# A change to a kernel

A Trainium2 kernel in Tile. Each change is traced through the code before it is run; then its result is given, and at the end why.

## The inputs

From the reference program:

~~~python
kernel_name = 'mk_adj_resnorm_d2_adj_512_050c91'
_drawn_inputs = setup_inputs
def setup_inputs(seed: int = 0):
    np.random.seed(seed)
    _w = jnp.asarray
    def _rec_inputs():
        import jax
        import jax.numpy as jnp
        _gk = jax.random.key(seed)
        x = -0.0002928 + 1 * jax.random.normal(jax.random.fold_in(_gk, 1), (3327, 512), jnp.float32)
        _a = jax.random.bernoulli(jax.random.fold_in(_gk, 2), 0.00961827, (3327, 3327))
        _af = _a.astype(jnp.float32)
        adj = _af
        return x, adj
    x, adj = _rec_inputs()
    def _L0_gnn_setup():
        import jax, jax.numpy as jnp
        import numpy as np
        N = 8192
        D = 512
        L = 2
        NEG_SLOPE = 0.01
        def _gat_layer(x, W, adj):
            proj = x @ W
            Wh, Ws = jnp.split(proj, 2, axis=-1)
            scores = Wh @ Ws.T
            a = jax.nn.softmax(scores, axis=-1) * adj
            out = a @ Wh
            out = out + x
            return jax.nn.leaky_relu(out, NEG_SLOPE)
        key = jax.random.key(seed)
        k1, k2, k3 = jax.random.split(key, 3)
        inputs = jax.random.normal(k1, (N, D), dtype=jnp.float32)
        adj = jax.random.randint(k2, (N, N), 0, 2).astype(jnp.float32)
        W_stack = jax.random.normal(k3, (L, D, 2 * D), dtype=jnp.float32) * (1.0 / np.sqrt(D))
        return {'inputs': inputs, 'adj': adj, 'W_stack': W_stack}
    _L0_gnn_all = _L0_gnn_setup()
    _L0_gnn_in = {k: v for k, v in _L0_gnn_all.items() if k in ('W_stack', )}
    del _L0_gnn_all
    def _L1_gnn_setup():
        import jax, jax.numpy as jnp
        import numpy as np
        def _bin_sign(v):
            return jnp.sign(v)
        def _bin_sign_z(v):
            return jnp.maximum(jnp.sign(v), 0.0)
        key = jax.random.key(seed)
        k1, k2, k3 = jax.random.split(key, 3)
        N, D_IN, D_OUT = (8192, 512, 512)
        x = jax.random.normal(k1, (N, D_IN), dtype=jnp.float32)
        support = jax.random.uniform(k2, (N, N), dtype=jnp.float32)
        weight = jax.random.normal(k3, (D_OUT, D_IN), dtype=jnp.float32)
        return {'x': x, 'support': support, 'weight': weight}
    _L1_gnn_all = _L1_gnn_setup()
    _L1_gnn_in = {k: v for k, v in _L1_gnn_all.items() if k in ('weight', )}
    del _L1_gnn_all
    return {
        "x": x,
        "adj": adj,
        "L0_gnn_W_stack": _L0_gnn_in["W_stack"],
        "L1_gnn_weight": _L1_gnn_in["weight"],
    }
def setup_inputs(seed=0):
    import zlib
    import numpy as np
    out = dict(_drawn_inputs(seed))
    spreads = {}
    factors = {}
    for name, (base, spread) in spreads.items():
        noise = np.random.default_rng([zlib.crc32(name.encode()), seed]).standard_normal(out[name].shape)
        drawn = base * np.exp(spread * noise) if base else spread * noise
        out[name] = jnp.asarray(drawn.astype(out[name].dtype))
    for name, factor in factors.items():
        out[name] = (out[name] * factor).astype(out[name].dtype)
    return out
~~~

## The kernel

This version passes the check below. Parts that the changes do not touch are left out, as marked.

~~~python
from contextlib import ExitStack
import concourse.bass as bass
import concourse.tile as tile
from concourse import mybir
from concourse.bass import ts
from concourse.masks import make_identity
from concourse._compat import with_exitstack
F32 = mybir.dt.float32
F16 = mybir.dt.float16
F8 = mybir.dt.float8e4
BF16 = mybir.dt.bfloat16
I32 = mybir.dt.int32
AF = mybir.ActivationFunctionType
ALU = mybir.AluOpType
AX = mybir.AxisListType
PSUM = bass.MemoryType.PSUM
P = 128
CT = 4
CW = CT * P
B = 32
HW = CW // 2
NEG_SLOPE = 0.01
EPS = 1e-5
FAR = -1e30
# ... lines 25 to 47 left out
):
    nc = tc.nc
    N, D = x.shape
    L = w_stack.shape[0]
    KD = D // P
    HD = D // 2
    NT = -(-N // P)
    NC = -(-NT // CT)
    NQ = NT // 2
# ... lines 57 to 61 left out
    def halves_of(c):
        return [g for g in (2 * c, 2 * c + 1) if g < NQ]
    def half_tiles(g):
        return (2 * g, 2 * g + 1)
    def half_cols(g):
        return g * HW, min(HW, N - g * HW)
    keep = ctx.enter_context(tc.tile_pool(name="keep", bufs=1))
    ring = ctx.enter_context(tc.tile_pool(name="ring", bufs=2))
    ops = ctx.enter_context(tc.tile_pool(name="ops", bufs=2))
    small = ctx.enter_context(tc.tile_pool(name="small", bufs=4))
    ps_ch = ctx.enter_context(tc.tile_pool(name="ps_ch", bufs=3, space=PSUM))
    ps_acc = ctx.enter_context(tc.tile_pool(name="ps_acc", bufs=4, space=PSUM))
    ps_tr = ctx.enter_context(tc.tile_pool(name="ps_tr", bufs=1, space=PSUM))
    LOOK = 2 * NQ + 4
    SBUFS = LOOK + 5
    def slot(shape, dtype, name):
        return ring.tile(shape, dtype, tag="s", bufs=SBUFS, name=name)
    ident = keep.tile([P, P], F32, name="ident")
    make_identity(nc, ident)
# ... lines 81 to 85 left out
    cnt = keep.tile([P, NQ * NQ], F16, name="cnt")
    nc.vector.memset(cnt, 0.0)
    deg = keep.tile([P, NQ, HW], F8, name="deg")
    nc.gpsimd.memset(deg, 0.0)
    dull = keep.tile([P, 2 * HW], F8, name="dull")
    pad = P - rows(NT - 1)
    there = keep.tile([P, 2], F32, name="there")
    nc.vector.reduce_sum(there[:, 0:1], ident[:, : P - pad], axis=AX.X)
    nc.vector.tensor_scalar(there[:, 1:2], there[:, 0:1], -1.0, -FAR, ALU.add, ALU.mult)
    wh = [keep.tile([P, 3, HD], F32, name=f"wh{q}") for q in range(NQ)]
# ... lines 96 to 98 left out
    adj_d = tc.dram_tile([NQ, P, NQ, 2, HW], F8, name="adj_d")
    xs_d = [tc.dram_tile([NQ, P, 7, 2, P], F32, name=f"xs_d{l}") for l in range(L)]
    xq_d = [tc.dram_tile([NQ // 2, 2, P, 13, P], F32, name=f"xq_d{l}") for l in range(L)]
    ws_d = [tc.dram_tile([NQ, P, 4, HD], F32, name=f"ws_d{l}") for l in range(L)]
    gs_d = [
        [tc.dram_tile([P, 7, 2, len(halves_of(c)) * P], F32, name=f"gs_d{l}_{c}")
         for c in range(NC)] for l in range(L)
    ]
    ge_d = [
        [tc.dram_tile([P, 5, 2, len(halves_of(c)) * P], F32, name=f"ge_d{l}_{c}")
         for c in range(NC)] for l in range(L)
    ]
    def load_rows(eng, dst, src, r):
        cut = r - r % 16
        engines = eng if isinstance(eng, tuple) else (eng,)
# ... lines 114 to 117 left out
    def load_laid(eng, dst, src, n):
        full = n // B
        cut = (n - full * B) // 16 * 16
        for a in range(P // B):
            if full:
                eng.dma_start(
                    out=dst[ts(a, B), :full],
                    in_=src[: full * B, ts(a, P)].rearrange("(r v) f -> v r f", v=B),
                )
            for lo, hi in ((0, cut), (cut, n - full * B)):
                if lo < hi:
                    eng.dma_start(
                        out=dst[a * B + lo : a * B + hi, full],
                        in_=src[full * B + lo : full * B + hi, ts(a, P)],
                    )
    def w_rows_of(l, h, k):
        return w_stack[l, :, ts(h, D)].rearrange("(p k) n -> k p n", k=KD)[k]
    def copy_out(n, dst, src):
        if n % 2:
            nc.scalar.copy(dst, src)
# ... lines 138 to 140 left out
    def seven(lane, name, multiply, c11, c12, c21, c22):
        pool, tag = lane
        bank, held = {}, {}
        def product(i, b, start):
            if start:
                bank[b] = pool.tile([P, HW], F32, tag=tag, name=f"p{b}_{name}")
            multiply(i, bank[b], start)
        def copied(i, b):
            if not held:
                two = slot([P, 2, HW], F32, f"h0_{name}"), slot([P, 2, HW], F32, f"h1_{name}")
                held.update(zip(("p1", "p5", "u2", "u3"), (t[:, e] for t in two for e in (0, 1))))
            nc.scalar.copy(held[i], bank[b])
        def add(to, a, b):
            nc.vector.tensor_tensor(to, a, b, ALU.add)
        return [
            lambda: (product(1, "Z", True), copied("p1", "Z")),
            lambda: (product(2, "X", True), add(c11, bank["X"], held["p1"])),
            lambda: (product(6, "Z", False), copied("u2", "Z")),
            lambda: (product(5, "Y", True), copied("p5", "Y")),
            lambda: (product(7, "Z", False), copied("u3", "Z"),
                     add(c22, held["p5"], held["u3"])),
            lambda: (product(3, "Y", False), add(c12, bank["Y"], held["u2"])),
            lambda: (product(4, "Z", False), nc.scalar.copy(c21, bank["Z"])),
# ... lines 164 to 166 left out
    def left_sums(a11, a12, a21, a22, s1, s2, s3, s4, eng=nc.vector, between=lambda: None):
        eng.tensor_tensor(s1, a21, a22, ALU.add)
        eng.tensor_tensor(s2, s1, a11, ALU.subtract)
        between()
        eng.tensor_tensor(s3, a11, a21, ALU.subtract)
        eng.tensor_tensor(s4, a12, s2, ALU.subtract)
    def right_sums(b11, b12, b21, b22, t1, t2, t3, t4):
        nc.vector.tensor_tensor(t1, b12, b11, ALU.subtract)
        nc.vector.tensor_tensor(t2, b22, t1, ALU.subtract)
        nc.vector.tensor_tensor(t3, b22, b12, ALU.subtract)
        nc.vector.tensor_tensor(t4, b21, t2, ALU.subtract)
    def weave(*lists):
        at = [
            ((i + 0.5) / len(part), n, do)
            for n, part in enumerate(lists) for i, do in enumerate(part)
# ... lines 182 to 187 stand in the diff
        nc.vector.transpose(
            xT[:, :, ts(a, P)].rearrange("p k (r v) -> p r k v", v=B),
            xt.rearrange("p r (u k) -> p r k u", u=B),
        )
    def key_sums(l, q, a, xT, between=lambda: None):
        j1, j2 = ts(2 * a, P), ts(2 * a + 1, P)
        s12 = slot([P, 2, 2, P], F32, f"s12_{l}_{q}")
        s34 = slot([P, 2, 2, P], F32, f"s34_{l}_{q}")
        of = {
            A11: xT[:, 0:2, j1], A12: xT[:, 2:4, j1], A21: xT[:, 0:2, j2],
            A22: xT[:, 2:4, j2], S1: s12[:, 0], S2: s12[:, 1], S3: s34[:, 0],
            S4: s34[:, 1], "s12": s12, "s34": s34,
        }
# ... lines 201 to 204 left out
    def quad_sums(l, i, pair0, pair1):
        of = (pair0, pair1)
        staged = [
            ops.tile([P, 14, P], F32, tag="xs", name=f"xq{e}_{l}_{i}") for e in range(2)
        ]
        held = [slot([P, 4, P], F32, f"xh{e}_{l}_{i}") for e in range(2)]
        at = {n: held[n // 4][:, n % 4] for n in range(6)}
        for e in range(2):
# ... lines 213 to 222 stand in the diff
            nc.scalar.copy(staged[e][:, n], src)
        def first():
            sub(at["x3"], x_(A22, 1, 0), x_(A22, 0, 0))
            sub(at["x22"], x_(S1, 0, 1), at["x3"])
            sub(at["x5"], x_(A12, 1, 1), x_(A12, 0, 1))
            add(at["x9"], x_(S1, 0, 1), at["x5"])
        def second():
            add(at["x25"], x_(A22, 1, 0), at["x22"])
            add(at["x1"], x_(A12, 1, 1), x_(A21, 1, 1))
            sub(at[0], x_(S3, 0, 0), x_(S4, 0, 0))
            add(at["x13"], at["x9"], at[0])
        def third():
            sub(at["x6"], x_(S4, 0, 1), at[0])
            sub(at[1], x_(A11, 0, 1), x_(A11, 1, 1))
            sub(at["x20"], at["x9"], at[1])
            sub(at["x7"], at[1], at["x13"])
        def fourth():
            sub(at["x18"], x_(S4, 1, 0), at["x7"])
            add(at[2], x_(S1, 0, 0), at["x9"])
            add(at["x19"], x_(S3, 0, 0), at[2])
            sub(at[3], x_(S3, 0, 0), at["x9"])
        def fifth():
            add(at["x23"], x_(A21, 0, 1), at[3])
            sub(at["x12"], at["x23"], x_(A21, 1, 1))
            sub(at["x11"], x_(A11, 1, 0), at["x23"])
            sub(at[4], at[3], x_(S1, 1, 0))
        def sixth():
            add(at["x16"], x_(S1, 0, 0), at[4])
            one(0, 10, x_(S2, 1, 0))
            whole(0, 11, of[1][S3])
            nc.gpsimd.dma_start(out=xq_d[l][i, 0], in_=staged[0][:, :13])
        def seventh():
            sub(at[5], x_(S3, 1, 1), at["x22"])
            sub(at["x17"], at[5], x_(S4, 1, 1))
            whole(1, 7, of[1][A12])
            whole(1, 9, of[1][S1])
# ... lines 259 to 262 left out
    def query_sums(l, c, gs, b12):
        w = len(halves_of(c)) * P
        two = [slot([P, 2, w], F32, f"ge{j}_{l}_{c}") for j in range(5)]
        at = {r: two[n // 2][:, n % 2] for n, r in enumerate(EXTRA)}
        def sub(r, a, b):
            nc.vector.tensor_tensor(at[r], a, b, ALU.subtract)
# ... lines 269 to 271 left out
        def first():
            sub(23, gs[B11][:, 0], gs[T3][:, 1])
            sub(22, gs[B21][:, 1], gs[T4][:, 0])
            sub(2, gs[T3][:, 1], b12[:, 0])
            sub(5, at[22], gs[B22][:, 1])
            sub(3, at[22], gs[T3][:, 0])
            store(0, 4)
        def second():
            sub(7, gs[B22][:, 0], gs[T1][:, 1])
            sub(13, at[7], gs[B21][:, 0])
            sub(21, at[23], gs[T4][:, 1])
            sub(20, at[7], gs[B11][:, 1])
            sub(9, at[21], at[13])
# ... lines 285 to 290 left out
    def transpose_w(l, h, k, lane):
        pool, tag = lane
        pt = pool.tile([P, D], F32, tag=tag, name=f"pwT_{l}_{h}_{k}")
        for d in range(KD):
            nc.tensor.transpose(pt[:, ts(d, P)], w_rows[l, h, d][:, ts(k, P)], ident)
        wT[l, h, k] = slot([P, D], F32, f"wTs_{l}_{h}_{k}")
        nc.scalar.copy(wT[l, h, k], pt)
    def load_w_laid(l, h, t):
        wt = w_laid[l, h, t] = slot([P, KD, P], F32, f"wl{h}_{l}_{t}")
        for a in range(P // B):
            nc.sync.dma_start(
                out=wt[ts(a, B)],
                in_=w_stack[l, ts(t, P), h * D + a * P : h * D + (a + 1) * P].rearrange(
# ... lines 304 to 306 left out
    def turn_w(l, h, t):
# ... lines 308 to 311 left out
        for k in range(KD):
            nc.vector.transpose(
                wT[l, h, k].rearrange("p (r c) -> p r c", c=P)[:, :, ts(t, B)],
                wt[:, :, ts(k, B)],
            )
    def sums_w(l):
        wsum_of[l] = ops.tile([P, 4, 2, HD], F32, tag="gb", bufs=1, name=f"wsum_{l}")
        def part(k, half):
# ... lines 320 to 322 left out
            for to, x1, x2 in ((t1, b12, b11), (t2, b22, t1)) if half == 0 else (
                (t3, b22, b12), (t4, b21, t2)
            ):
                nc.vector.tensor_tensor(to, x1, x2, ALU.subtract)
        return [lambda k=k, half=half: part(k, half) for half in range(2) for k in range(2)]
    def product_m(l, lane):
        pm = {}
        def one(d, k):
# ... lines 331 to 333 left out
            nc.tensor.matmul(
                pm[d], wT[l, 0, k][:, ts(d, P)], wT[l, 1, k], start=(k == 0), stop=(k == KD - 1)
# ... lines 336 to 339 left out
    def project(l, pre):
        src = x if l == 0 else x1_d
        xTs, rows_of = {}, {}
        def load_x(c):
            rows_of[c] = []
            for t in tiles_of(c):
# ... lines 346 to 349 left out
                else:
                    xt = slot([P, P // B, P], F32, f"xr_{l}_{t}")
                    if rows(t) < P:
                        nc.gpsimd.memset(xt[:, rows(t) // B :], 0.0)
                    load_laid(nc.sync, xt, some, rows(t))
                rows_of[c].append(xt)
        def transpose_first(lane):
            pool, tag = lane
            xTs[0] = pre.tile([P, KD, CW], F32, tag="xT", bufs=2, name=f"xT_{l}_0")
            pts = [pool.tile([P, CW], F32, tag=tag, name=f"pxt_{l}_{k}") for k in range(KD)]
            xts = [t.rearrange("r (p k) -> r k p", k=KD) for t in rows_of[0]]
            for a in range(CT):
                for k in range(KD):
                    nc.tensor.transpose(pts[k][:, ts(a, P)], xts[a][:, k], ident)
            for k in range(KD):
                copy_out(k, xTs[0][:, k], pts[k])
        def transpose_x(c, a):
            if a == 0:
                xTs[c] = pre.tile([P, KD, CW], F32, tag="xT", bufs=2, name=f"xT_{l}_{c}")
# ... lines 369 to 373 left out
        wa = pre.tile([P, KD, D], F32, tag="wa", bufs=1, name=f"wa_{l}")
# ... lines 375 to 388 left out
        m = pre.tile([P, KD, D], F32, tag="m", bufs=1, name=f"m_{l}")
        if l == 0:
            m_of[l] = [m[:, 0:2], m[:, 2:4]]
        msum = pre.tile([P, 4, 2, HD], F32, tag="msum", bufs=1, name=f"msum_{l}")
# ... lines 393 to 397 left out
        def keys(c, a, between=lambda: None):
# ... lines 399 to 402 left out
            to = xs_d[l][q]
            for raw in (A11, A12, A22):
                nc.gpsimd.dma_start(out=to[:, raw], in_=of[raw])
            nc.gpsimd.dma_start(out=to[:, S1 : S2 + 1], in_=of["s12"])
            nc.gpsimd.dma_start(out=to[:, S3 : S4 + 1], in_=of["s34"])
            return of
        def project_values(c, a, lane, between=lambda: None):
# ... lines 410 to 413 left out
            def multiply(i, bank, start):
                for k in range(2):
                    nc.tensor.matmul(
                        bank, of[LEFT[i]][:, k], wr[RIGHT[i]][:, k],
# ... lines 418 to 430 left out
        def queries(c, lanes):
            xT = xTs[c]
            if len(halves_of(c)) == 1:
                two = [slot([P, 2, 2, P], F32, f"gt{e}_{l}_{c}") for e in range(2)]
                lo, hi = (slot([P, 2, HW], F32, f"gsp_{l}_{c}_{e}") for e in range(2))
                gs = {B11: lo[:, :, :P], B21: hi[:, :, :P], B22: hi[:, :, P:]}
                gs.update(zip((T1, T2, T3, T4), (t[:, e] for t in two for e in range(2))))
            else:
                gs = {i: slot([P, 2, HW], F32, f"gsp_{l}_{c}_{i}") for i in range(7)}
# ... lines 440 to 442 left out
            if len(halves_of(c)) == 1:
                def one(e):
                    pg = ps_ch.tile([P, HW], F32, tag="ch", name=f"pg_{l}_{c}_{e}")
                    for k in range(KD):
                        nc.tensor.matmul(
                            pg, m[:, k, ts(e, P)], xT[:, k, :HW],
# ... lines 449 to 457 left out
            b12 = slot([P, 2, HW], F32, f"b12_{l}_{c}")
            lo, hi = xT[:, 0:2], xT[:, 2:4]
            xr = {B11: lo[:, :, :HW], B21: hi[:, :, :HW], B22: hi[:, :, HW:]}
            for i in (T1, T2, T3, T4):
                xr[i] = slot([P, 2, HW], F32, f"xt_{l}_{c}_{i}")
            def sums():
                right_sums(xr[B11], lo[:, :, HW:], *(xr[i] for i in (B21, B22, T1, T2, T3, T4)))
            def multiply(et):
                def go(i, bank, start):
                    for k in range(2):
                        nc.tensor.matmul(
                            bank, ml[LEFT[i]][:, k, ts(et, P)], xr[RIGHT[i]][:, k],
# ... lines 470 to 483 left out
        def sums_m():
            of = left(*m_of[l])
            left_sums(
                *(of[i] for i in (A11, A12, A21, A22, S1, S2, S3, S4)),
                eng=nc.gpsimd if l else nc.vector,
            )
            if l > 0:
                for e in range(2):
                    nc.scalar.copy(m[:, 2 * e : 2 * e + 2], m_of[l][e])
# ... lines 493 to 520 left out
        for c in range(NC):
            turns = []
            if c + 1 < NC:
# ... lines 524 to 530 left out
                turns += [part.pop(0) for part in pairs_of[c + 1]]
# ... lines 532 to 538 left out
            else:
# ... lines 540 to 543 left out
                rest.append(pairs.pop())
                quad = []
                if c in QUADS[l]:
                    quad = quad_sums(l, c, of_pair[2 * c], of_pair[2 * c + 1])
                weave(one + two, pairs, turns, quad)
# ... lines 549 to 551 left out
    def binary_weight(k, wt):
# ... lines 553 to 555 left out
        nc.vector.scalar_tensor_tensor(sg, wt, 0.0, neg, ALU.is_gt, ALU.subtract)
        bw.append(sg)
    def attention(l, att):
        last = l == L - 1
        steps = [(g, q) for g in range(NQ) for q in range(NQ)]
        ahead = [(c, q, s) for c in range(NC) for q in range(NQ) for s in range(2)]
        sc, top, total, off, adj, acc, gs, xs, ch = ({} for _ in range(9))
# ... lines 563 to 568 stand in the diff
            if c % 2 and i < 5:
                return gb[:, i, :, : len(halves_of(c)) * P]
            return ga[:, i, :, : len(halves_of(c)) * P]
        def query_extra(c, j):
            return (ga if c % 2 else gb)[:, j, :, : len(halves_of(c)) * P]
        def load_gs(c, i, n=1):
            for i in range(i, i + n):
# ... lines 576 to 589 left out
        def product(c, q, bank, a, b, start):
            if start:
                w = len(halves_of(c)) * P
                ch[bank] = ps_ch.tile([P, w], F32, tag="ch", name=f"p{bank}_{l}_{c}_{q}")
            for k in range(2):
                nc.tensor.matmul(
                    ch[bank], xs[c, q, a][:, k], query(c, b)[:, k],
                    start=(start and k == 0), stop=(k == 1), skip_group_check=True,
                )
        def quad_scores(c, i):
            mine = halves_of(c)
            w = len(mine) * P
            for q in (2 * i, 2 * i + 1):
                for g in mine:
                    sc[g, q] = slot([P, 2, HW], F32, f"s_{l}_{g}_{q}")
            lo, hi = mine[0], mine[-1]
            at = {}
            for e in range(4):
# ... lines 608 to 616 stand in the diff
                (23, 12, 1, 4, 7, 6, 18, 17, 14, 22, 25, 21, 19, 5, 2, 16, 9, 20, 13, 15, 0),
                "PPPPPPPPQQQQQQQRRRRST",
            ))
            def one(r):
                b = begins.get(r) or joins[r]
                if r in begins:
                    bank[b] = ps_ch.tile([P, w], F32, tag="ch", name=f"p{b}_{l}_{c}_{i}")
                if r in QUERY:
                    kind, k = QUERY[r]
                    right = query(c, kind)[:, k]
                else:
                    n = EXTRA.index(r)
                    right = query_extra(c, n // 2)[:, n % 2]
                nc.tensor.matmul(
                    bank[b], xs[c, i, f"x{r}"], right, start=r in begins, stop=True,
# ... lines 632 to 672 stand in the diff
                place_ = (4.75, 5.35, 5.75, 6.35)[n]
                got.append((place_, lambda g=g, q=q: maximum(g, q)))
            for at_, do in got:
                k = int(at_ // 1)
                early.setdefault(v + k, []).append((at_ - k, do))
        def maximum(i, q):
            t = sc[i, q]
            if q == NQ - 1 and pad:
# ... lines 681 to 683 left out
            if q == 1:
                top[i] = att.tile([P, 2, HW], F32, tag=f"top{i % 2}", bufs=1,
# ... lines 686 to 689 left out
        def scores(c, q, s):
# ... lines 691 to 695 left out
            if s == 0:
                for i in mine:
                    sc[i, q] = slot([P, 2, HW], F32, f"s_{l}_{i}_{q}")
            w = len(mine) * P
            lo, hi = sc[mine[0], q][:, :, :w], sc[mine[-1], q][:, :, HW - w :]
            c11, c21, c12, c22 = lo[:, 0], lo[:, 1], hi[:, 0], hi[:, 1]
            def copied(name, bank):
                ch[name] = att.tile([P, w], F32, tag=name, bufs=1, name=f"{name}_{l}_{c}_{q}")
                nc.scalar.copy(ch[name], ch[bank])
            def z1():
                product(c, q, "Z", A11, B11, True)
                copied("p1", "Z")
            def x2():
                product(c, q, "X", A12, B21, True)
            def add11():
                nc.vector.tensor_tensor(c11, ch["X"], ch["p1"], ALU.add)
            def z6():
                product(c, q, "Z", S2, T2, False)
                copied("u2", "Z")
            def y5():
                product(c, q, "Y", S1, T1, True)
# ... lines 717 to 725 stand in the diff
                nc.vector.tensor_tensor(c12, ch["Y"], ch["u2"], ALU.add)
            def z4():
                product(c, q, "Z", A22, T4, False)
                nc.scalar.copy(c21, ch["Z"])
            if s == 1:
                after.append((-0.05, lambda: maximum(mine[0], q)))
                if q == NQ - 1:
                    after.extend(column_max(mine[0]))
                    for i in mine[1:]:
                        for n, (_, do) in zip((2, 2, 3, 4), column_max(i)):
                            early.setdefault(v + n, []).append((0.68, do))
# ... lines 737 to 741 left out
        def column_max(g):
            w = HW // B
            part = small.tile([P, w], F32, tag="mxq", bufs=1, name=f"mxq_{l}_{g}")
            quad = small.tile([P, P // B, w], F32, tag="mx4", bufs=1, name=f"mx4_{l}_{g}")
            whole = small.tile([P, w], F32, tag="mx", bufs=1, name=f"mx_{l}_{g}")
            t = top[g]
            def fold():
                nc.vector.tensor_tensor(t[:, 0], t[:, 0], t[:, 1], ALU.max)
            def turn():
                nc.vector.transpose(t[:, 1], t[:, 0])
                nc.vector.reduce_max(
                    part, t[:, 1].rearrange("p (r u) -> p r u", u=B), axis=AX.X
# ... lines 754 to 774 stand in the diff
            at = att.tile([P, 2, HW], F32, tag="adj", bufs=4, name=f"adj_{l}_{g}_{q}")
            adj[g, q] = at
            def some(j, m, w=HW):
                k = j * N + i0
                if k + m * N <= N * N:
                    return adjT.rearrange("j i -> (j i)")[k : k + m * N].rearrange(
                        "(j i) -> j i", i=N
# ... lines 782 to 789 left out
                return
            nc.sync.dma_start(out=at[:, 0], in_=some(j1, P))
            cut = r - r % 16
            nc.sync.dma_start(out=at[:cut, 1], in_=some(j2, cut))
            nc.sync.dma_start(out=at[cut : r - 1, 1], in_=some(j2 + cut, r - 1 - cut))
            nc.sync.dma_start(out=at[r - 1 : r, 1, :n], in_=some(j2 + r - 1, 1, n))
# ... lines 796 to 804 stand in the diff
                nc.scalar.activation(total[g], sc[g, q], AF.Exp)
            nc.scalar.activation(sc[g, q], sc[g, q], AF.Exp)
        def running(g, q):
            if q > 0:
                nc.vector.tensor_tensor(total[g], total[g], sc[g, q], ALU.add)
        def masked(g, q):
            s = sc[g, q]
            nc.vector.tensor_tensor(s, s, adj[g, q], ALU.mult)
            sums(g, q, s)
        def narrow(g, q):
            t = adj[g, q, "b"] = att.tile(
                [P, 2, HW], F8, tag="adj_b", bufs=2, name=f"ab_{l}_{g}_{q}"
            )
            nc.scalar.copy(t, adj[g, q], saturate=False)
# ... lines 819 to 823 left out
        def exact(g, q):
            at = adj.pop((g, q))
            i = g * NQ + q
# ... lines 827 to 831 left out
        def sums(g, q, s):
            t = att.tile([P, 3, P], F32, tag="as", bufs=3, name=f"as_{l}_{g}_{q}")
            a11, a21, a12, a22 = s[:, 0, :P], s[:, 0, P:], s[:, 1, :P], s[:, 1, P:]
            s2, s3, s4 = (t[:, i] for i in range(3))
            nc.gpsimd.tensor_tensor(s3, a11, a21, ALU.subtract)
            nc.gpsimd.tensor_tensor(a21, a21, a22, ALU.add)
            nc.gpsimd.tensor_tensor(s2, a21, a11, ALU.subtract)
            nc.gpsimd.tensor_tensor(s4, a12, s2, ALU.subtract)
            asum[g, q] = a11, a12, s2, s3, a21, s4, a22
        def load_ws(g, q):
            t = att.tile([P, 4, HD], F32, tag="ws", bufs=WS, name=f"ws_{l}_{g}_{q}")
            nc.sync.dma_start(out=t, in_=ws_d[l][q])
            ws[g, q] = t
        def values(g, q):
# ... lines 846 to 855 left out
            def one(i):
                nc.tensor.matmul(
                    acc[g][i // 2][:, i % 2], a[i], b[i],
                    start=(q == 0 and i % 2 == 0), stop=(q == NQ - 1), skip_group_check=True,
                )
            got = [((i + 0.5) / 7, lambda i=i: one(i)) for i in range(7)]
            if q == NQ - 1:
                got += [
# ... lines 864 to 866 left out
            return got
        def take_out(g, i):
            def s(name):
                out_[name] = att.tile([P, HD], F32, tag=f"o{name}", bufs=1,
# ... lines 871 to 877 left out
            if i == 1:
                nc.scalar.copy(s("p1"), acc[g][0][:, 0])
                nc.vector.tensor_tensor(lo[:, :HD], acc[g][0][:, 1], out_["p1"], ALU.add)
            elif i == 3:
                nc.vector.tensor_tensor(s("u2"), acc[g][1][:, 0], out_["p1"], ALU.add)
                nc.vector.tensor_tensor(s("u3"), acc[g][1][:, 1], out_["u2"], ALU.add)
            elif i == 5:
                c12 = lo[:, HD:]
                nc.vector.tensor_tensor(c12, acc[g][2][:, 0], out_["u2"], ALU.add)
                nc.vector.tensor_tensor(hi[:, HD:], acc[g][2][:, 0], out_["u3"], ALU.add)
                nc.vector.tensor_tensor(c12, acc[g][2][:, 1], c12, ALU.add)
            elif i == 6:
                nc.vector.tensor_tensor(hi[:, :HD], acc[g][3][:, 0], out_["u3"], ALU.add)
# ... lines 891 to 897 stand in the diff
            held = {}
            def norm():
                for i in range(2):
                    nc.tensor.transpose(pz[:, i], sm[:, ts(i, P)], ident)
                nc.vector.reduce_sum(rz, pz, axis=AX.X)
                nc.vector.reciprocal(rz, rz)
            def fetch(i):
                t = mine[i]
                span = slice(t * P, t * P + rows(t))
                for name, src in (("xres", x1_d), ("x0", x)) if last else (("xres", x),):
                    xr = ring.tile([P, D], F32, tag="xr", name=f"{name}_{l}_{t}")
                    load_rows(nc.sync, xr, src[span, :], rows(t))
                    held[i, name] = xr
            def residual(i):
# ... lines 912 to 914 left out
                nc.vector.scalar_tensor_tensor(
                    hh[:r], hh[:r], rz[:r, i : i + 1], held[i, "xres"][:r], ALU.mult, ALU.add
# ... lines 917 to 923 left out
            def sign(i):
# ... lines 925 to 929 left out
                top_ = att.tile([P, HD], F16, tag="op1", bufs=1, name=f"ba_{t}")
# ... lines 931 to 933 left out
                if g < SOON:
                    to = att.tile([P, HD], F16, tag="ou2", bufs=1, name=f"pk_{t}")
                else:
                    to = packed(t)
                nc.vector.scalar_tensor_tensor(
                    to[:r], hh[:r, :HD], mv[:r, t, 0:1], top_[:r], ALU.is_gt, ALU.add
                )
                if g < SOON:
                    nc.gpsimd.dma_start(out=pk_d[:, t], in_=to)
            fetch(0)
            wait = [lambda: None] if g == NQ - 2 else []
# ... lines 945 to 950 left out
            ] if g < NQ - 1 else [
# ... lines 952 to 954 left out
        if last:
            wts = {}
            def load_weight(k):
                wts[k] = ring.tile([P, D], F32, tag="h", name=f"wT_{k}")
                nc.sync.dma_start(out=wts[k], in_=weightT[ts(k, P), :])
# ... lines 960 to 962 left out
            for n, do in enumerate(checks):
                early.setdefault(NQ * SOON + 2 + n, []).append((0.66, do))
            n0, n1 = len(ahead) - LOOK + 1, len(steps)
            some = part(0, 0, SOON) + part(0, SOON, EARLY)
            for n, e in enumerate(some):
                at = n * (n1 - n0) / len(some)
                early.setdefault(n0 + int(at), []).append(
                    (0.15 + 0.75 * (at - int(at)), lambda e=e: aggregate(*e))
                )
            early.setdefault(n1 - 2, []).append((0.9, lambda: constants(0, NT - 2)))
            for n in range(3):
                early.setdefault(n1 - 4 + n, []).append((0.95, lambda n=n: load_h(n)))
        else:
            end = len(ahead) - LOOK
            parts = []
            for i in range(2 * KD):
                h, t = divmod(i, KD)
                early[end - 22 + 2 * i] = [(0.9, lambda h=h, t=t: load_w_laid(l + 1, h, t))]
                early.setdefault(end - 6 + i, []).append(
# ... lines 982 to 990 left out
            for i, do in enumerate(product_m(l + 1, ch_lane)):
                early.setdefault(end + 3 + i * n // (KD * KD), []).append(
                    (0.3 + 0.4 * (i % 2), do)
                )
            early.setdefault(end + 7, []).append((0.6, lambda: parts.extend(sums_w(l + 1))))
            def turn_first(a):
                if a == 0:
                    x_first[l + 1] = ops.tile(
                        [P, KD, CW], F32, tag="ga", bufs=1, name=f"xT_{l + 1}_0"
                    )
                turn_x(x_first[l + 1], a, laid.pop(0))
            def load_first(a):
                laid.append(slot([P, P // B, P], F32, f"xr_{l + 1}_{a}"))
                load_laid(nc.sync, laid[-1], x1_d[ts(a, P), :], P)
# ... lines 1005 to 1007 left out
            for a in range(CT):
                early.setdefault(n - 9 + a, []).append((0.9, lambda a=a: load_first(a)))
                early.setdefault(n - 4 + a // 2, []).append((0.45, lambda a=a: turn_first(a)))
            for a in range(CT // 2):
                early.setdefault(n - 2, []).append((0.6 + a / 10, lambda a=a: keys_of_first(a)))
            for i in range(4):
                early.setdefault(end + 7 + i, []).append((0.65, lambda: parts.pop(0)()))
        first = NQ * (NQ - 3) - 4
        mine = [i for i, e in enumerate(steps) if e[1] % L == l]
        late = [i for i in mine if i >= first][::-1]
        alone = list(range(11 - LOOK, -2, 2))
        room = [i for i, e in enumerate(steps[:first]) if e[1] % L != l and 3 <= e[1] < 10]
# ... lines 1020 to 1024 left out
        later, after = [], []
        for v in range(-LOOK - 4, len(steps)):
# ... lines 1027 to 1039 left out
            c, i = divmod(u, 2 * NQ)
            if 0 <= c < NC - 1 and 20 <= i < 25:
                load_gs(c + 1, i - 20)
            if 0 < c < NC and i == 0:
                load_gs(c, 5, 2)
            if 0 <= c < NC and 1 <= i < 6:
                load_ge(c, i - 1)
            work, after = after, []
# ... lines 1048 to 1056 stand in the diff
                    (0.6, lambda: narrow(*of)), (0.61, lambda: degrees(*of)),
                    (0.62, lambda: exact(*of)),
                ]
                after.append((0.5, lambda of=of: keep_blocks(*of)))
            if later:
                work += [(0.7, later.pop(0))]
            if 0 <= u < len(ahead):
                work += scores(*ahead[u])
            if v >= 0:
                work += values(*steps[v])
            work += early.get(v, [])
            for _, do in sorted(work, key=lambda e: e[0]):
                do()
            if v >= 0 and steps[v][1] == NQ - 1:
# ... lines 1071 to 1077 left out
        some = part(1, 0, EARLY) + part(2, 0, EARLY)
# ... lines 1079 to 1082 left out
        finale(att)
    JL = 4
    NS = -(-NQ // JL)
    SOON = NQ - 3
    EARLY = NQ - 1
# ... lines 1088 to 1090 left out
    def load_products(v):
        n = v - NQ * SOON - NQ
# ... lines 1093 to 1104 left out
        n = v - NQ * (NQ - 2) - 5
        if 0 <= n < NS:
            load_aggregate(0, n)
        n = v - NQ * NQ + 3 * NS
        if 0 <= n < 3 * NS:
            load_aggregate(1 + n // NS, n % NS)
    def part(g, lo, hi):
        return [(g, p, a, e) for p in range(lo, hi) for a in range(2) for e in range(2)]
    def load_aggregate(g, s):
        n = min(JL, NQ - s * JL)
        t = slot([P, JL, 2, HW], F8, f"ahl_{g}_{s}")
# ... lines 1116 to 1118 left out
    def aggregate(g, p, a, e):
        if (p, a, e) == (0, 0, 0):
            pool, tag = tr_lane if g == 3 else ch_lane
            po[g] = pool.tile([P, 2, HW], F32, tag=tag, name=f"agg_{g}")
        nc.tensor.matmul(
            po[g][:, e], packed(2 * p + a)[:, ts(e, P)], ah[g, p][:, a],
            start=(p, a, e) == (0, 0, 0), stop=(p, a) == (NQ - 1, 1), skip_group_check=True,
        )
    r_of, h_of, pw, out_of, late = {}, {}, {}, {}, {}
    def constants(lo, hi):
        if lo == 0:
            late["nmr"] = small.tile([P, NT], F32, tag="nmr", bufs=1, name="nmr")
            late["near"] = small.tile([P, 1], F32, tag="near", bufs=1, name="near")
# ... lines 1132 to 1147 left out
    def checks_of():
        def exact_all():
            late["bad"] = small.tile([P, 2], F32, tag="bad", bufs=1, name="bad")
            nc.vector.reduce_max(late["bad"][:, 0:1], cnt, axis=AX.X)
        def most(n):
            if n == 0:
                m = late["most"] = slot([P, 4, HW], F16, "most")
# ... lines 1155 to 1157 left out
                nc.vector.tensor_tensor(m, m, deg[:, 8:12], ALU.max)
                nc.vector.tensor_tensor(m[:, 0], m[:, 0], deg[:, 12], ALU.max)
            else:
                m, bad = late.pop("most"), late["bad"]
                nc.vector.reduce_max(bad[:, 1:2], m.rearrange("p g i -> p (g i)"), axis=AX.X)
                nc.vector.tensor_scalar(bad[:, 1:2], bad[:, 1:2], FIELD / P, None, ALU.is_ge)
                nc.vector.tensor_tensor(bad[:, 0:1], bad[:, 0:1], bad[:, 1:2], ALU.add)
# ... lines 1165 to 1171 stand in the diff
        return [exact_all] + [lambda n=n: most(n) for n in range(3)] + [lambda: None, across]
    checks = checks_of()
    def finale(att):
        near = late["near"]
        def cut(g, i=None):
            cols = slice(0, HW) if i is None else ts(i, P)
            if g not in r_of:
                c = slot([P, 2, HW], F32, f"cut_{g}")
                r_of[g] = slot([P, 2, 2, HW], F16, f"r_{g}"), c
# ... lines 1181 to 1184 left out
        def part_two(g, i=None):
            cols = slice(0, HW) if i is None else ts(i, P)
            r, c = r_of[g]
            lo, hi = r[:, 0, :, cols], r[:, 1, :, cols]
            nc.vector.tensor_scalar(hi, c[:, :, cols], WHOLE, WHOLE, ALU.add, ALU.subtract)
# ... lines 1190 to 1192 left out
        def linear(t):
            g, i = divmod(t, 2)
            pw[t] = ps_acc.tile([P, D], F32, tag="acc", name=f"pxw_{t}")
            for k in range(KD):
                nc.tensor.matmul(
                    pw[t], r_of[g][0][:, k // 2, k % 2, ts(i, P)], bw[k],
# ... lines 1199 to 1216 left out
        def scaled(t, *engines, by_act=False):
# ... lines 1218 to 1227 left out
            else:
                nc.vector.tensor_scalar(h, h, m2[:r, 0:1], rs[:r], ALU.subtract, ALU.mult)
            load_rows(engines, out[t * P : t * P + r, :], h, r)
        g0 = NQ - 1
        for t in range(4):
            standard(t)
        for g in range(3):
            for e in part(g, EARLY, NQ):
# ... lines 1236 to 1241 left out
        work = [(3.6, lambda: cut(2)), (3.72, lambda: part_two(2))]
        for g in range(3, NQ):
            todo = part(g, 0, NQ)
            work += [
# ... lines 1246 to 1248 left out
            if g + 1 < NQ:
                work += [
                    (g + s / NS, lambda g=g, s=s: load_aggregate(g + 1, s)) for s in range(NS)
                ]
            if g < g0:
                work += [(g + 1.0, lambda g=g: cut(g)), (g + 1.06, lambda g=g: part_two(g))]
        for t in range(NT):
            at = first + gap * t
            if t % 2 == 0 and t >= 6:
                work.append((at - 2.0, lambda t=t: load_h(t // 2)))
            if t >= 4:
                work.append((min(at - 1.0, g0), lambda t=t: standard(t)))
            if t < NT - 2:
                work += [
# ... lines 1263 to 1267 left out
        work.append((g0 + 0.05, lambda: flagged.append(
            nc.values_load(late["flag"][0:1, 0:1], min_val=0, max_val=2 * CW)
        )))
        for _, do in sorted(work, key=lambda e: e[0]):
# ... lines 1272 to 1283 left out
        with cmp.Else():
            for t in range(NT):
                r = rows(t)
                pf = ps_acc.tile([P, KD, P], F32, tag="acc", name=f"aggf_{t}")
                for j in range(NT):
# ... lines 1289 to 1299 left out
                    for k in range(KD):
                        nc.tensor.matmul(
                            pf[:, k, :r], xf[: rows(j), ts(k, P)], at[: rows(j), :r],
# ... lines 1303 to 1314 left out
                h = h_of[t] = att.tile([P, D], F32, tag="adj", bufs=4, name=f"hf_{t}")
# ... lines 1316 to 1320 left out
    for l in range(L):
        with tc.tile_pool(name=f"pre{l}", bufs=1, reuse_waits="tile") as pre:
            with tc.manual_schedule():
                project(l, pre)
        with tc.tile_pool(name=f"att{l}", bufs=2, reuse_waits="tile") as att:
            with tc.manual_schedule():
                attention(l, att)
_OUTS = [((3327, 512), "float32")]
def kernel(**inputs):
# ... lines 1330 to 1334 left out
    laid = {
        "x": inputs["x"],
        "adjT": _np.asarray(inputs["adj"]).T,
        "w_stack": inputs["L0_gnn_W_stack"],
        "weightT": _np.asarray(inputs["L1_gnn_weight"]).T,
# ... lines 1340 to 1342 left out
    for name, a in laid.items():
        a = _np.ascontiguousarray(a)
        arrays[f"in_{name}_dram"] = a
        args.append(nc.dram_tensor(f"in_{name}_dram", a.shape, _mybir.dt.from_np(a.dtype), kind="ExternalInput").ap())
    for i, (shape, dtype) in enumerate(_OUTS):
        dt = _mybir.dt.from_np(_np.dtype(dtype))
        args.append(nc.dram_tensor(f"out_{i}_dram", shape, dt, kind="ExternalOutput").ap())
# ... lines 1350 to 1353 left out
~~~

## The check

Each version is built for the chip and then run in the instruction-level simulator with its race detector on. The run must end, and the outputs must be finite and agree with the reference within bounds. A version can fail by a data race, a semaphore race, a deadlock, NaN or inf, wrong values, a read of memory that it has not written, or a refusal by the build. The simulator fills memory that was never written with NaN and refuses most reads of bytes that still belong to an earlier tile. Tile gives a tile its slot at its first write; tiles of one tag take their slots in the order in which the code first writes them, while other ready work may be reordered; a deadlock over slots is found when the kernel is built.

## Change 1, to the kernel above

~~~diff
--- before.py
+++ after.py
@@ -182,6 +182,7 @@
         ]
         for _, _, do in sorted(at, key=lambda e: e[:2]):
             do()
+    beside = {}
     ch_lane, acc_lane, tr_lane = (ps_ch, "ch"), (ps_acc, "acc"), (ps_tr, "tr")
     w_rows, w_laid, wT, m_of, wsum_of, x_first, keys_first = ({} for _ in range(7))
     def turn_x(xT, a, xt):
@@ -213,10 +214,10 @@
             at.update({f"x{r}": staged[e][:, n] for n, r in enumerate(STAGED[e])})
         def x_(which, p, k):
             return of[p][which][:, k]
-        def sub(to, a, b):
-            nc.gpsimd.tensor_tensor(to, a, b, ALU.subtract)
-        def add(to, a, b):
-            nc.gpsimd.tensor_tensor(to, a, b, ALU.add)
+        def sub(to, a, b, eng=nc.gpsimd):
+            eng.tensor_tensor(to, a, b, ALU.subtract)
+        def add(to, a, b, eng=nc.gpsimd):
+            eng.tensor_tensor(to, a, b, ALU.add)
         def whole(e, n, src):
             nc.scalar.copy(staged[e][:, n : n + 2], src)
         def one(e, n, src):
@@ -563,6 +564,7 @@
         asum, ws, out_, early = {}, {}, {}, {}
         WS = 3
         quads = QUADS[l]
+        beside[l] = ps_tr.tile([P, 2, HW], F32, tag="tr", name=f"beside_{l}")
         ga = ops.tile([P, 7, 2, HW], F32, tag="ga", bufs=1, name=f"ga_{l}")
         gb = ops.tile([P, 5, 2, HW], F32, tag="gb", bufs=1, name=f"gb_{l}")
         def query(c, i):
@@ -608,9 +610,9 @@
                 q = 2 * i + e // 2
                 at[f"c{e}0"] = sc[lo, q][:, e % 2, :w]
                 at[f"c{e}1"] = sc[hi, q][:, e % 2, HW - w :]
-            t, bank = ("p1", "u3", "u2", "p5"), {}
+            bank = {}
             def fresh(n):
-                at[n] = att.tile([P, w], F32, tag=t[n], bufs=1, name=f"q{n}_{l}_{c}_{i}")
+                at[n] = att.tile([P, w], F32, tag=n, bufs=1, name=f"q{n}_{l}_{c}_{i}")
                 return at[n]
             begins = {11: "P", 8: "Q", 3: "R", 24: "S", 10: "T"}
             joins = dict(zip(
@@ -632,41 +634,33 @@
                     skip_group_check=True,
                 )
             def keep_as(b, name):
-                nc.scalar.copy(fresh(name) if isinstance(name, int) else at[name], bank[b])
+                nc.scalar.copy(at[name] if name[0] == "c" else fresh(name), bank[b])
             def seed(b, name):
                 nc.scalar.copy(bank[b], at[name])
-            def add(to, a, b, eng=nc.vector):
-                eng.tensor_tensor(at[to], at[a], at[b], ALU.add)
-            def out(name, b, other=None):
-                nc.vector.tensor_tensor(at[name], bank[b], at[name if other is None else other], ALU.add)
+            def out(name, b, other):
+                nc.vector.tensor_tensor(at[name], bank[b], at[other], ALU.add)
             place = {r: (n + 0.5) / 6.5 for n, r in enumerate(ORDER)}
             got = [(at_, lambda r=r: one(r)) for r, at_ in place.items()]
             for r, b, name in (
-                (11, "P", "c10"), (8, "Q", "c21"), (23, "P", "c11"), (14, "Q", "c01"),
-                (16, "R", 1), (12, "P", "c31"), (22, "Q", 3), (9, "R", 2), (1, "P", "c30"),
-                (25, "Q", 0), (20, "R", 1), (4, "P", "c20"), (7, "P", "c00"), (24, "S", 2),
-                (6, "P", 3), (5, "Q", "c01"), (10, "T", 2),
+                (11, "P", "c10"), (8, "Q", "c21"), (23, "P", "c11"), (14, "Q", "c31"),
+                (22, "Q", "u2"), (1, "P", "c30"), (25, "Q", "p1"), (20, "R", "c01"),
+                (4, "P", "c20"), (13, "R", "c00"),
             ):
                 got.append((place[r] + 0.03, lambda b=b, name=name: keep_as(b, name)))
-            pool = nc.gpsimd
+            for r, b, name, other in (
+                (16, "R", "c10", "c10"), (12, "P", "c31", "c31"), (9, "R", "c11", "c11"),
+                (21, "Q", "c10", "c10"), (7, "P", "c00", "c00"), (24, "S", "p1", "p1"),
+                (6, "P", "c01", "c01"), (5, "Q", "c01", "c01"), (15, "S", "c20", "c20"),
+                (18, "P", "c21", "c21"), (2, "Q", "c11", "c11"), (10, "T", "c21", "c21"),
+                (17, "P", "c30", "p1"), (0, "T", "c31", "c31"),
+            ):
+                got.append((
+                    place[r] + 0.082, lambda name=name, b=b, other=other: out(name, b, other)
+                ))
             got += [
-                (1.0, lambda: add("c10", "c10", 1, pool)),
-                (1.15, lambda: add("c31", "c31", "c01", pool)),
-                (1.45, lambda: add("c11", "c11", 2, pool)),
-                (2.2, lambda: out("c10", "Q")),
-                (2.4, lambda: seed("Q", 3)),
-                (2.5, lambda: out("c00", "R")),
-                (2.82, lambda: add(0, 0, 2)),
-                (3.05, lambda: add("c00", "c00", 0, pool)),
-                (3.22, lambda: out("c20", "S")),
-                (3.38, lambda: out("c21", "P")),
-                (3.54, lambda: out("c11", "Q")),
-                (3.6, lambda: seed("P", "c30")),
-                (3.85, lambda: out("c30", "P", 0)),
-                (4.005, lambda: out("c31", "T")),
-                (4.1, lambda: add(1, 1, 3)),
-                (4.2, lambda: add("c21", "c21", 2)),
-                (4.3, lambda: add("c01", "c01", 1)),
+                (2.42, lambda: seed("Q", "u2")),
+                (3.65, lambda: seed("P", "c30")),
+                (4.1, lambda: nc.vector.tensor_tensor(at["c00"], at["c00"], at["p1"], ALU.add)),
             ]
             tops = [(g, q) for q in (2 * i, 2 * i + 1) for g in mine]
             for n, (g, q) in enumerate(tops):
@@ -717,9 +711,8 @@
                 copied("p5", "Y")
             def z7():
                 product(c, q, "Z", S3, T3, False)
-                copied("u3", "Z")
             def add22():
-                nc.vector.tensor_tensor(c22, ch["p5"], ch["u3"], ALU.add)
+                nc.vector.tensor_tensor(c22, ch["Z"], ch["p5"], ALU.add)
             def y3():
                 product(c, q, "Y", S4, B22, False)
             def add12():
@@ -754,21 +747,23 @@
                 )
             def across():
                 for a in range(P // B):
-                    nc.vector.tensor_copy(quad[:B, a], part[ts(a, B)])
+                    nc.scalar.copy(quad[:B, a], part[ts(a, B)])
                 nc.vector.reduce_max(
                     whole[:B], quad[:B].rearrange("p a r -> p r a"), axis=AX.X
                 )
                 for a in range(1, P // B):
-                    nc.vector.tensor_copy(whole[ts(a, B)], whole[:B])
+                    nc.scalar.copy(whole[ts(a, B)], whole[:B])
             def back():
-                off[g] = att.tile([P, 1, HW], F32, tag=f"off{g % 2}", bufs=1,
+                off[g] = att.tile([P, HW], F32, tag=f"off{g % 2}", bufs=1,
                                   name=f"off_{l}_{g}")
                 nc.vector.transpose(
-                    off[g][:, 0].rearrange("p (r u) -> p r u", u=B),
+                    off[g].rearrange("p (r u) -> p r u", u=B),
                     whole.unsqueeze(2).to_broadcast([P, w, B]),
                 )
                 if half_cols(g)[1] < HW:
-                    nc.vector.memset(off[g][:, 0, half_cols(g)[1] :], -FAR)
+                    nc.vector.memset(off[g][:, half_cols(g)[1] :], -FAR)
+                if g == 0:
+                    spread(g)
             return [(-0.04, fold), (0.2, turn), (0.5, across), (0.7, back)]
         def load_adj(g, q):
             i0, n = half_cols(g)
@@ -796,9 +791,12 @@
             if n < HW:
                 nc.sync.dma_start(out=at[r - 1 : r, 1, n:], in_=some(j2 + r - 2, 1)[:, n:])
             nc.sync.dma_start(out=at[r:, 1], in_=some(j2, P - r))
+        def spread(g):
+            nc.scalar.copy(beside[l][:, 0], off[g])
         def shift(g, q):
             s = sc[g, q]
-            nc.vector.tensor_tensor(s, s, off[g].to_broadcast([P, 2, HW]), ALU.subtract)
+            at = beside[l][:, 0:1]
+            nc.vector.tensor_tensor(s, s, at.to_broadcast([P, 2, HW]), ALU.subtract)
         def exponential(g, q):
             if q == 0:
                 total[g] = att.tile([P, 2, HW], F32, tag="total", name=f"total_{l}_{g}")
@@ -891,7 +889,7 @@
         def finish(g):
             sm = total[g][:, 0]
             nc.gpsimd.tensor_tensor(sm, sm, total[g][:, 1], ALU.add)
-            pz = ps_tr.tile([P, 2, P], F32, tag="tr", name=f"pz_{l}_{g}")
+            pz = beside[l][:, 1].rearrange("p (i r) -> p i r", i=2)
             rz = small.tile([P, 2], F32, tag="rz", name=f"rz_{l}_{g}")
             hs = out_.pop(g)
             mine = half_tiles(g)
@@ -1048,9 +1046,11 @@
             if 0 <= v + 3 < len(steps):
                 s3 = steps[v + 3]
                 work += [(0.0, lambda: shift(*s3)), (0.12, lambda: exponential(*s3))]
+                if s3[1] == NQ - 1 and s3[0] + 1 < NQ:
+                    work.append((0.9, lambda: spread(s3[0] + 1)))
             if 0 <= v + 2 < len(steps):
                 s2 = steps[v + 2]
-                work += [(0.01, lambda: running(*s2)), (0.4, lambda: masked(*s2))]
+                work += [(0.2, lambda: running(*s2)), (0.4, lambda: masked(*s2))]
             if v + 2 in blocks:
                 of = blocks[v + 2]
                 work += [
@@ -1165,7 +1165,7 @@
         def across():
             flag = small.tile([1, 1], F32, tag="flag", bufs=1, name="flag")
             late["flag"] = small.tile([1, 1], I32, tag="flag_i", bufs=1, name="flag_i")
-            pb = ps_tr.tile([1, P], F32, tag="tr", name="pbad")
+            pb = beside[L - 1][:1, 1, :P]
             nc.tensor.transpose(pb, late["bad"][:, 0:1], ident)
             nc.vector.reduce_max(flag, pb, axis=AX.X)
             nc.vector.tensor_copy(late["flag"], flag)
~~~

### Trace

1. The diff, in order.
 - A dict `beside = {}` at kernel level.
 - `sub`/`add` of `quad_sums` gain `eng=nc.gpsimd`.
 - `attention` makes `beside[l]`, [P, 2, HW] F32 in `ps_tr`, tag "tr", bufs=1.
 - Quad temporaries are named by tag ("u2", "p1"), and the copy/add list is rewritten over banks P, Q, R, S, T.
 - `add22` reads bank Z directly; tag "u3" goes.
 - `across` of `column_max` copies on ScalarE.
 - `off[g]` becomes [P, HW]; `spread` copies it to `beside[l][:, 0]`, which `shift` reads.
 - `pz` and `pb` become views of `beside[..][:, 1]`.
 - `spread(g+1)` at 0.9; `running` moves from 0.01 to 0.2.

2. Sizes. N=3327 gives NT=26, NQ=13, NC=7, LOOK=30. `beside[l]` is 2·256·4 = 2048 bytes, exactly one PSUM bank, as the old `pz` allocation padded to a bank. The off tile keeps its 1024 bytes. The `eng` defaults leave `quad_sums` identical.

3. Does off[g+1] exist when `spread` runs? `shift(g+1, 0)` runs at v = 13(g+1)-3, key 0.0. `spread(g+1)` runs at v = 13(g+1)-4, key 0.9.
 - Even half g=2c: its last score step is u=26c+25, and `after.extend(column_max(mine[0]))` puts `back` in the next trip, v=26c-4, key 0.7. For g=2 that is v=22: back 0.7, spread 0.9.
 - Odd half: `early.setdefault(v + n, [])` with n=4 from v=26c-5 gives v=26c-1; its spread is at 26c+9.
 - g=0: `if g == 0: spread(g)` inside `back`, v=-4, and the first shift is at v=-3.
 - g=12: back and spread both fall at v=152, 0.7 then 0.9. `s3[0] + 1 < NQ` stops a spread(13).
 The trip arithmetic assumes u=v+LOOK, whose line is left out. The old code already needed off[g] before key 0.0 of the later trip, so 0.7 before 0.9 holds anyway.

4. Does `spread(g+1)` overwrite data still in use? The last `shift(g, 12)` is emitted at 0.0 of the same trip and the spread at 0.9, so Tile sees a write after read on one tile. `s3` is late bound, but the lambda runs inside its own trip. The tag "off{g%2}" is now released after one read, earlier than before.

5. Shared bank, halves 0 and 1. `norm` transposes into half 1 while half 0 holds the offsets. The Trainium skill's PSUM page says a starting matmul clears written bits over the bank, not data, and unwritten bytes stay readable by VectorE. Half 0 therefore survives, and nothing accumulates onto it. Collisions: TensorE, ScalarE and VectorE all touch this bank, but through one tile, and Tile serializes same-bank pairs of two engines within a tensor. `pz` is [P, 256] split into i=2, r=128, the old shape. `pb` is [1, 128], written by a [128, 1] transpose. `shift` has one PSUM input and one SBUF input, both fp32, output in SBUF: legal.

6. Can the single "tr" slot deadlock? `beside[0]` is first written in attention(0). `product_m` there uses `ch_lane`. `beside[1]` is first written by spread(0) of layer 1, after `project(1)`. `aggregate` uses `tr_lane` only for g == 3, whose `part(3, ...)` is emitted in `finale`. The attention tail emits only parts 1 and 2. The lines draining finish(12) are left out; `norm` would have to fall after po[3] to create a cycle, and no printed line does that. `across` of the checks is at v = 13·10+7, within attention(1).

7. Quad sums, old against new, with P11 meaning bank P after product 11.
 - c10: P11+R16+Q21 in both.
 - c31: P12+Q14+T0 in both.
 - c11: P23+R9+Q2 in both.
 - c20: P4+S15 in both.
 - c21: Q8+P18+T10 in both.
 - c01: old Q5+(R20+P6); new R20 kept, then P6 and Q5 added.
 - p1: old 0 = Q25+S24; new the same.
 - c00: old P7+R13+0; new R13+P7+p1.
 - c30: P17 (seeded with P1) plus that sum, in both.
 - Seed of Q: Q22 in both, now held in u2.
 Only rounding order changes.

8. Order of the quad actions. ORDER is left out, but places are 0.077+0.154n and the old times pin much of it. 17 with out at 3.85 fits n=24 (3.769), 0 with 4.005 fits n=25 (3.923), 2 with 3.54 fits n=22, 18 with 3.38 fits n=21, 15 with 3.22 fits n=20. The new offset 0.082 reproduces these.
 - Seed Q moves 2.4 to 2.42: no place lies between 2.385 and 2.538, so 19 stays behind it.
 - Seed P moves 3.6 to 3.65: place 3.615 lies between. That slot belonging to 17 would be a fault, but 17 fits 3.769 and the new list puts 10 before 17. Closed as far as printed lines allow.
 - c00: 13 must precede 7. Slots n=13..15 fit 21, 13 and 7. The old `out("c00", "R")` at 2.5 allows either order of the last two. The new lists place 13 right after 4 and 7 after 21, consistent with 13 at n=14 and 7 at n=15. Not provable without ORDER.

9. Bank slots, tag "ch", bufs=3. R's last reader is the copy after 13, before 24 begins S at 2.538 or later. S's last reader is at 3.236, before T at about 3.615. T ends at 4.005; the next quad's P starts at 4.077. No cycle.

10. Tags "p1" and "u2". p1 is last read at 4.1 instead of 3.85; the next quad writes it near 5.7. After the last quad, `scores` for the q that follows it writes p1 in `z1` at 4 plus a left-out key. Even with z1 before 0.1, the ScalarE copy would wait for a VectorE add that needs neither that copy nor `add11` unless `add11` stands ahead of it; x2 lies between z1 and add11. u2 is read at 2.42, earlier than before. c00 is complete at 4.1, before its first maximum at 4.75.

11. `keep_as`: names starting with "c" copy into existing score slices, "u2" and "p1" go through `fresh`. "p1" is kept after 25 before S24 adds to it, as the old sum at 2.82 required both. Each `out` has one PSUM operand.

12. `add22`: c22 = Z after z7, plus p5, the same value. It must be emitted before z4 adds into Z. The key list is left out; the definitions run z7, add22, y3, add12, z4, as in `seven`, where c22 is added right after product 7. Tile then holds z4 behind the read.

13. `running` at 0.2 is still before `masked` at 0.4, which overwrites sc. `exponential` at 0.12 touches the s3 scores and, at q=0, another total tile of two. ScalarE copies in `across` start at partitions 0, 32, 64, 96 over 32 partitions, and Tile orders them with the reductions. The memset tail column 255 of off[12] is copied too, so padding still gives exp = 0.

14. Weighing. No certain fault was found. The riskiest new access is `shift` reading `beside[l][:, 0:1]` in a bank that transposes also write; it is closed by the 0.7/0.9/0.0 ordering and by bits-only clearing. Residual doubt lies in ORDER for 13 against 7 and in the keys of add22 and z1. The forecast is that the version passes.

Verdict before the run: it passes the check (chance of passing: 82 in 100).

### Result

The version passed the check.

## Why change 1 passed

A near version deadlocked:

~~~text
DeadlockException: Deadlock detected!
Tile ws_0_1_3_3163 (needed by I-3164, InstDMACopy from kernel.py::836) is waiting for a slot of tag 'ws' of pool 'att0' (bufs=3); all of that tag's slots are held by ws_0_1_0_3010, ws_0_1_1_3050, ws_0_1_2_3111.
Tile pz_0_0_3151 (needed by I-3152, InstMatmult from kernel.py::895) is waiting for a slot of tag 'ch' of pool 'ps_ch' (bufs=3); all of that tag's slots are held by pP_0_1_4_3063, pQ_0_1_4_3070, pR_0_1_4_3079.
If the tiles on a line above must be live at the same time, raise bufs= for their tag or give some of them another tag.
  line 1344, in kernel: with _tile.TileContext(nc) as tc:
~~~

From that version to this one (the hunks that bear on the fault; 2 others are left out):

~~~diff
--- before.py
+++ after.py
@@ -564,5 +565,5 @@
         WS = 3
         quads = QUADS[l]
-        offs = ps_tr.tile([P, 2, HW], F32, tag="tr", name=f"offs_{l}")
+        beside[l] = ps_tr.tile([P, 2, HW], F32, tag="tr", name=f"beside_{l}")
         ga = ops.tile([P, 7, 2, HW], F32, tag="ga", bufs=1, name=f"ga_{l}")
         gb = ops.tile([P, 5, 2, HW], F32, tag="gb", bufs=1, name=f"gb_{l}")
@@ -754,13 +755,14 @@
                     nc.scalar.copy(whole[ts(a, B)], whole[:B])
             def back():
-                flat = att.tile([P, HW], F32, tag=f"off{g % 2}", bufs=1, name=f"off_{l}_{g}")
+                off[g] = att.tile([P, HW], F32, tag=f"off{g % 2}", bufs=1,
+                                  name=f"off_{l}_{g}")
                 nc.vector.transpose(
-                    flat.rearrange("p (r u) -> p r u", u=B),
+                    off[g].rearrange("p (r u) -> p r u", u=B),
                     whole.unsqueeze(2).to_broadcast([P, w, B]),
                 )
                 if half_cols(g)[1] < HW:
-                    nc.vector.memset(flat[:, half_cols(g)[1] :], -FAR)
-                off[g] = offs[:, g % 2 : g % 2 + 1]
-                nc.scalar.copy(off[g][:, 0], flat)
+                    nc.vector.memset(off[g][:, half_cols(g)[1] :], -FAR)
+                if g == 0:
+                    spread(g)
             return [(-0.04, fold), (0.2, turn), (0.5, across), (0.7, back)]
         def load_adj(g, q):
@@ -790,7 +792,10 @@
                 nc.sync.dma_start(out=at[r - 1 : r, 1, n:], in_=some(j2 + r - 2, 1)[:, n:])
             nc.sync.dma_start(out=at[r:, 1], in_=some(j2, P - r))
+        def spread(g):
+            nc.scalar.copy(beside[l][:, 0], off[g])
         def shift(g, q):
             s = sc[g, q]
-            nc.vector.tensor_tensor(s, s, off[g].to_broadcast([P, 2, HW]), ALU.subtract)
+            at = beside[l][:, 0:1]
+            nc.vector.tensor_tensor(s, s, at.to_broadcast([P, 2, HW]), ALU.subtract)
         def exponential(g, q):
             if q == 0:
@@ -885,5 +890,5 @@
             sm = total[g][:, 0]
             nc.gpsimd.tensor_tensor(sm, sm, total[g][:, 1], ALU.add)
-            pz = []
+            pz = beside[l][:, 1].rearrange("p (i r) -> p i r", i=2)
             rz = small.tile([P, 2], F32, tag="rz", name=f"rz_{l}_{g}")
             hs = out_.pop(g)
@@ -891,8 +896,7 @@
             held = {}
             def norm():
-                pz.append(ps_ch.tile([P, 2, P], F32, tag="ch", name=f"pz_{l}_{g}"))
                 for i in range(2):
-                    nc.tensor.transpose(pz[0][:, i], sm[:, ts(i, P)], ident)
-                nc.vector.reduce_sum(rz, pz[0], axis=AX.X)
+                    nc.tensor.transpose(pz[:, i], sm[:, ts(i, P)], ident)
+                nc.vector.reduce_sum(rz, pz, axis=AX.X)
                 nc.vector.reciprocal(rz, rz)
             def fetch(i):
@@ -1043,4 +1047,6 @@
                 s3 = steps[v + 3]
                 work += [(0.0, lambda: shift(*s3)), (0.12, lambda: exponential(*s3))]
+                if s3[1] == NQ - 1 and s3[0] + 1 < NQ:
+                    work.append((0.9, lambda: spread(s3[0] + 1)))
             if 0 <= v + 2 < len(steps):
                 s2 = steps[v + 2]
~~~

The easiest place to break is where the row-total transposes get their PSUM. While a quad runs, P, Q and one of R, S, T can fill all three "ch" slots. This version asks for no slot there: `pz = beside[l][:, 1].rearrange("p (i r) -> p i r", i=2)` is a view of a bank held for the whole layer.

Half 1 is free because offsets use only half 0. For every half after the first, `spread` writes `beside[l][:, 0]` at 0.9, after the last `shift` of the half before at 0.0 and before its own first `shift`; for half 0 it runs inside `back`, before any `shift`.

The near version kept offsets in both halves, `offs[:, g % 2 : g % 2 + 1]`, and took `pz` from `ps_ch`. Its message says `pz_0_0_3151`, needed by I-3152, waits for "ch" while `pP_0_1_4_3063`, `pQ_0_1_4_3070` and `pR_0_1_4_3079` hold all three slots. Likely the products and reads that would free one stand behind that transpose in the written order. `ws_0_1_3_3163` waiting on "ws" is likely downstream, since value products wait too.

The deciding rule, from the message and the stated slot behaviour, is that a new tile needs a free slot of its tag, while a view of a live tile needs none. The build ended there, so nothing of the near version reached a chip.

The trace in hindsight. The forecast was right. Steps 3 to 6 decided it: offset order, shared bank and the single "tr" slot; step 9 adds the "ch" count.

Recounted: spread(2) at v=22, key 0.9, after back at 0.7; half 12 at v=152; checks' across at v=137; product slots 2.385, 2.538, 3.615 and 3.769.

Steps 3, 6, 8, 10 and 12 rested partly on left-out lines. Step 8's "Not provable without ORDER" and step 12's key list are settled for the simulator: values agreed, and no slot cycle was found. Step 9 did not weigh that moving `pz` to "ch" would ask for a fourth live bank. Bank sharing on a chip: not run.

To carry over. When a short-lived PSUM tile moves between a ring and a long-lived bank, count the ring's live tiles at the point where it is first written. If it becomes a view instead, check that its half of the bank holds no data still to be read.
